# Head aggregation: copying finished PSUM sums out once per group of four tiles instead of once per tile, with bank clears, take counts and wait values adjusted to match

A Trainium2 kernel in raw Bass, reviewed for correctness before it was run.

## The reference

~~~python
import numpy as np
import jax
import jax.numpy as jnp
def _softmax(x, axis=-1):
    return jax.nn.softmax(x, axis=axis)
def _gelu(x):
    return jax.nn.gelu(x, approximate=True)
def _silu(x):
    return jax.nn.silu(x)
def _sigmoid(x):
    return jax.nn.sigmoid(x)
def _layernorm(x, axis=-1, eps=1e-05):
    m = jnp.mean(x, axis=axis, keepdims=True)
    v = jnp.var(x, axis=axis, keepdims=True)
    return (x - m) / jnp.sqrt(v + eps)
def _scatter_add(tgt, idx, src, axis=0):
    return tgt.at[idx].add(src)
def _segment_sum(src, seg, n):
    return jax.ops.segment_sum(src, seg, n)
kernel_name = 'mk_gnn_ffn_d1_gnn_r8_c108a9'
def setup_inputs(seed: int=0):
    np.random.seed(seed)
    _w = jnp.asarray
    def _rec_inputs():
        import jax
        import jax.numpy as jnp
        _gk = jax.random.key(seed)
        x = -0.0003713 + 1 * jax.random.normal(jax.random.fold_in(_gk, 1), (6250, 256), jnp.float32)
        _s = jax.random.randint(jax.random.fold_in(_gk, 2), (100000,), 0, 6250, jnp.int32)
        _d = jax.random.randint(jax.random.fold_in(_gk, 3), (100000,), 0, 6250, jnp.int32)
        _loop = jnp.arange(6250, dtype=jnp.int32)
        src = jnp.concatenate([_s, _d, _loop])
        dst = jnp.concatenate([_d, _s, _loop])
        _o = jnp.argsort(dst, stable=True)
        src = src[_o]
        dst = dst[_o]
        return (x, src, dst)
    x, src, dst = _rec_inputs()
    def _L0_gnn_setup():
        import jax, jax.numpy as jnp
        import numpy as np
        ALPHA = 0.2
        LN_EPS = 1e-05
        def _gat_layer(x, src, dst, W, b, a, g, beta, N, concat):
            h = x @ W.T + b
            d = W.shape[0]
            s_src = h @ a[:d]
            s_dst = h @ a[d:]
            score = s_src[src] + s_dst[dst]
            e = jnp.exp(-jax.nn.leaky_relu(score, ALPHA))
            h_prime = jax.ops.segment_sum(e[:, None] * h[dst], src, num_segments=N)
            mu = jnp.mean(h_prime, axis=-1, keepdims=True)
            var = jnp.var(h_prime, axis=-1, keepdims=True)
            h_prime = (h_prime - mu) * jax.lax.rsqrt(var + LN_EPS) * g + beta
            return jax.nn.elu(h_prime) if concat else h_prime
        key = jax.random.key(seed)
        ks = jax.random.split(key, 13)
        N, E, F, D, H = (6250, 100000, 256, 64, 8)
        S = 0.02
        inp = {'embeds': jax.random.normal(ks[0], (N, F), dtype=jnp.float32), 'W_heads': jax.random.normal(ks[1], (H, D, F), dtype=jnp.float32) * S, 'b_heads': jax.random.normal(ks[2], (H, D), dtype=jnp.float32) * S, 'a_heads': jax.random.normal(ks[3], (H, 2 * D), dtype=jnp.float32) * S, 'g_heads': jnp.ones((H, D), dtype=jnp.float32), 'beta_heads': jnp.zeros((H, D), dtype=jnp.float32), 'W_out': jax.random.normal(ks[4], (F, D * H), dtype=jnp.float32) * S, 'b_out': jax.random.normal(ks[5], (F,), dtype=jnp.float32) * S, 'a_out': jax.random.normal(ks[6], (2 * F,), dtype=jnp.float32) * S, 'g_out': jnp.ones((F,), dtype=jnp.float32), 'beta_out': jnp.zeros((F,), dtype=jnp.float32), 'edge_index': jax.random.randint(ks[7], (2, E), 0, N, dtype=jnp.int32)}
        return inp
    _L0_gnn_all = _L0_gnn_setup()
    _L0_gnn_in = {k: v for k, v in _L0_gnn_all.items() if k in ('W_heads', 'b_heads', 'a_heads', 'g_heads', 'beta_heads', 'W_out', 'b_out', 'a_out', 'g_out', 'beta_out')}
    del _L0_gnn_all
    def _L0_ffn_setup():
        import jax, jax.numpy as jnp
        import numpy as np
        NUM_EXPERTS = 8
        TOP_K = 2
        B, S, D = (8, 1024, 256)
        def _moe(tokens, router_w, w1, b1, w2, b2):
            N = tokens.shape[0]
            E = router_w.shape[0]
            logits = tokens.astype(jnp.float32) @ router_w.astype(jnp.float32).T
            probs = jax.nn.softmax(logits, axis=-1)
            rw, re = jax.lax.top_k(probs, TOP_K)
            if TOP_K > 1:
                rw = rw / jnp.maximum(rw.sum(-1, keepdims=True), 1e-12)
            rw = rw.astype(tokens.dtype)
            combine = jnp.zeros((N, E), tokens.dtype).at[jnp.arange(N)[:, None], re].set(rw)
            out = tokens
            for e in range(E):
                h = jax.nn.gelu(tokens @ w1[e] + b1[e], approximate=False)
                y = h @ w2[e] + b2[e]
                out = out + combine[:, e:e + 1] * y
            return out
        key = jax.random.key(seed)
        ks = jax.random.split(key, 4)
        scale = 1.0 / np.sqrt(D).astype(np.float32)
        return {'input_embeddings': jax.random.normal(ks[0], (B, S, D), jnp.float32), 'router_w': jax.random.normal(ks[1], (NUM_EXPERTS, D), jnp.float32) * scale, 'w1': jax.random.normal(ks[2], (NUM_EXPERTS, D, D), jnp.float32) * scale, 'b1': jnp.zeros((NUM_EXPERTS, D), jnp.float32), 'w2': jax.random.normal(ks[3], (NUM_EXPERTS, D, D), jnp.float32) * scale, 'b2': jnp.zeros((NUM_EXPERTS, D), jnp.float32)}
    _L0_ffn_all = _L0_ffn_setup()
    _L0_ffn_in = {k: v for k, v in _L0_ffn_all.items() if k in ('router_w', 'w1', 'b1', 'w2', 'b2')}
    del _L0_ffn_all
    return {'x': x, 'src': src, 'dst': dst, 'L0_gnn_W_heads': _L0_gnn_in['W_heads'], 'L0_gnn_b_heads': _L0_gnn_in['b_heads'], 'L0_gnn_a_heads': _L0_gnn_in['a_heads'], 'L0_gnn_g_heads': _L0_gnn_in['g_heads'], 'L0_gnn_beta_heads': _L0_gnn_in['beta_heads'], 'L0_gnn_W_out': _L0_gnn_in['W_out'], 'L0_gnn_b_out': _L0_gnn_in['b_out'], 'L0_gnn_a_out': _L0_gnn_in['a_out'], 'L0_gnn_g_out': _L0_gnn_in['g_out'], 'L0_gnn_beta_out': _L0_gnn_in['beta_out'], 'L0_ffn_router_w': _L0_ffn_in['router_w'], 'L0_ffn_w1': _L0_ffn_in['w1'], 'L0_ffn_b1': _L0_ffn_in['b1'], 'L0_ffn_w2': _L0_ffn_in['w2'], 'L0_ffn_b2': _L0_ffn_in['b2']}
def reference(x, src, dst, L0_gnn_W_heads, L0_gnn_b_heads, L0_gnn_a_heads, L0_gnn_g_heads, L0_gnn_beta_heads, L0_gnn_W_out, L0_gnn_b_out, L0_gnn_a_out, L0_gnn_g_out, L0_gnn_beta_out, L0_ffn_router_w, L0_ffn_w1, L0_ffn_b1, L0_ffn_w2, L0_ffn_b2):
    import jax
    import jax.numpy as jnp
    def _L0_gnn_ref(embeds, W_heads, b_heads, a_heads, g_heads, beta_heads, W_out, b_out, a_out, g_out, beta_out, edge_index):
        import jax, jax.numpy as jnp
        import numpy as np
        ALPHA = 0.2
        LN_EPS = 1e-05
        def _gat_layer(x, src, dst, W, b, a, g, beta, N, concat):
            h = x @ W.T + b
            d = W.shape[0]
            s_src = h @ a[:d]
            s_dst = h @ a[d:]
            score = s_src[src] + s_dst[dst]
            e = jnp.exp(-jax.nn.leaky_relu(score, ALPHA))
            h_prime = jax.ops.segment_sum(e[:, None] * h[dst], src, num_segments=N)
            mu = jnp.mean(h_prime, axis=-1, keepdims=True)
            var = jnp.var(h_prime, axis=-1, keepdims=True)
            h_prime = (h_prime - mu) * jax.lax.rsqrt(var + LN_EPS) * g + beta
            return jax.nn.elu(h_prime) if concat else h_prime
        N = embeds.shape[0]
        src, dst = (edge_index[0], edge_index[1])
        H = W_heads.shape[0]
        heads = [_gat_layer(embeds, src, dst, W_heads[i], b_heads[i], a_heads[i], g_heads[i], beta_heads[i], N, concat=True) for i in range(H)]
        x = jnp.concatenate(heads, axis=1)
        out = _gat_layer(x, src, dst, W_out, b_out, a_out, g_out, beta_out, N, concat=False)
        return jax.nn.elu(out)
    def _L0_ffn_ref(input_embeddings, router_w, w1, b1, w2, b2):
        import jax, jax.numpy as jnp
        import numpy as np
        NUM_EXPERTS = 8
        TOP_K = 2
        B, S, D = (8, 1024, 256)
        def _moe(tokens, router_w, w1, b1, w2, b2):
            N = tokens.shape[0]
            E = router_w.shape[0]
            logits = tokens.astype(jnp.float32) @ router_w.astype(jnp.float32).T
            probs = jax.nn.softmax(logits, axis=-1)
            rw, re = jax.lax.top_k(probs, TOP_K)
            if TOP_K > 1:
                rw = rw / jnp.maximum(rw.sum(-1, keepdims=True), 1e-12)
            rw = rw.astype(tokens.dtype)
            combine = jnp.zeros((N, E), tokens.dtype).at[jnp.arange(N)[:, None], re].set(rw)
            out = tokens
            for e in range(E):
                h = jax.nn.gelu(tokens @ w1[e] + b1[e], approximate=False)
                y = h @ w2[e] + b2[e]
                out = out + combine[:, e:e + 1] * y
            return out
        b, s, d = input_embeddings.shape
        tokens = input_embeddings.reshape(b * s, d)
        return _moe(tokens, router_w, w1, b1, w2, b2).reshape(b, s, d)
    edge_index = jnp.stack([src, dst])
    x = x + _L0_gnn_ref(_layernorm(x, axis=-1), L0_gnn_W_heads, L0_gnn_b_heads, L0_gnn_a_heads, L0_gnn_g_heads, L0_gnn_beta_heads, L0_gnn_W_out, L0_gnn_b_out, L0_gnn_a_out, L0_gnn_g_out, L0_gnn_beta_out, edge_index)
    x = x + _L0_ffn_ref(_layernorm(x, axis=-1)[None], L0_ffn_router_w, L0_ffn_w1, L0_ffn_b1, L0_ffn_w2, L0_ffn_b2)[0]
    return x
_drawn_inputs = setup_inputs
def setup_inputs(seed=0):
    import zlib
    import numpy as np
    out = dict(_drawn_inputs(seed))
    spreads = {'L0_gnn_g_heads': (1.0, 0.2),
     'L0_gnn_beta_heads': (0.0, 0.1),
     'L0_gnn_g_out': (1.0, 0.2),
     'L0_gnn_beta_out': (0.0, 0.1),
     'L0_ffn_b1': (0.0, 0.381),
     'L0_ffn_b2': (0.0, 0.1)}
    factors = {}
    for name, (base, spread) in spreads.items():
        noise = np.random.default_rng([zlib.crc32(name.encode()), seed]).standard_normal(out[name].shape)
        drawn = base * np.exp(spread * noise) if base else spread * noise
        out[name] = jnp.asarray(drawn.astype(out[name].dtype))
    for name, factor in factors.items():
        out[name] = (out[name] * factor).astype(out[name].dtype)
    return out
~~~

## The kernel before

This version passed the check below.

Parts that the change does not touch are left out, as marked.

~~~python
import concourse.bass as bass
from concourse import mybir
from contextlib import ExitStack
FP32 = mybir.dt.float32
BF16 = mybir.dt.bfloat16
FP16 = mybir.dt.float16
I32 = mybir.dt.int32
U16 = mybir.dt.uint16
U32 = mybir.dt.uint32
ALU = mybir.AluOpType
ACT = mybir.ActivationFunctionType
AX = mybir.AxisListType
P = 128
NODES = 6250
FEAT = 256
HEADS = 8
HDIM = 64
HD = HEADS * HDIM
EDGES = 206250
EXPERTS = 8
LN_EPS = 1e-5
SLOPE = 0.2
NB = max(n for n in range(1, P + 1) if NODES % n == 0)
BLOCKS = NODES // NB
CHUNK_BLOCKS = 10
CHUNKS = BLOCKS // CHUNK_BLOCKS
assert CHUNKS * CHUNK_BLOCKS == BLOCKS and CHUNK_BLOCKS % 2 == 0 and BLOCKS % 2 == 0 and BLOCKS <= 64
EP = max(p for p in range(1, P + 1) if EDGES % p == 0)
ECOLS = EDGES // EP
EVEN = 112
assert EVEN % 16 == 0 and EVEN < min(NB, EP)
PARTS = 6
PCOLS = ECOLS // PARTS
assert PARTS * PCOLS == ECOLS
PART_TILES = (EP * PCOLS + 2 * (P - 1) * BLOCKS) // P
GROUP = 4
HALVES = 2
MOST_TILES = (EDGES + P * BLOCKS) // P
LANE_GROUPS = 2
STEPS = -(-MOST_TILES // (GROUP * LANE_GROUPS)) * GROUP * LANE_GROUPS
COLS = -(-STEPS // P) * P
GROUPS = STEPS // GROUP
LANE_RING = 2
LANE_CHUNKS = GROUPS // LANE_GROUPS
assert LANE_CHUNKS * LANE_GROUPS == GROUPS
PIECES = 3
DST_LOW = 1024
MAGIC = 1.5 * 2.0 ** 23
TILE_SHIFT = P.bit_length() - 1
assert 1 << TILE_SHIFT == P
SUM_BANKS = 4
assert SUM_BANKS & (SUM_BANKS - 1) == 0
NOWHERES = 2
NOWHERE = 100000.0
NO_NODE = 1000.0
HEADS_RING, OUT_RING = 6, 9
assert LANE_CHUNKS % LANE_RING == 0
EXP_SET = "natural_log_exp_and_others"
ROW1 = HD + HEADS
ROW2 = FEAT + 4
class Chain:
    def __init__(self, eng, sem, base=0):
        self.eng, self.sem, self.base, self.n = eng, sem, base, 0
    def mark(self, ins):
        ins.then_inc(self.sem, 1)
        self.n += 1
    def wait(self):
        self.eng.wait_ge(self.sem, self.base + self.n)
def column(ap, width):
    return ap.unsqueeze(2).to_broadcast([ap.shape[0], ap.shape[1], width])
def middle(ap, count):
    return ap.unsqueeze(1).to_broadcast([ap.shape[0], count, ap.shape[1]])
class Beside:
# ... lines 74 to 83 left out
class Stage:
    def __init__(self, nc, ctx, sems, name):
        self.nc, self.ctx, self.sems, self.name = nc, ctx, sems, name
    def sb(self, name, shape, dt=FP32):
        return self.ctx.enter_context(self.nc.sbuf_tensor(f"{self.name}_{name}", shape, dt))
    def ps(self, name, shape, dt=FP32):
        return self.ctx.enter_context(self.nc.psum_tensor(f"{self.name}_{name}", shape, dt))
    def sem(self, name):
        return self.sems.enter_context(self.nc.semaphore(f"{self.name}_{name}"))
    def block(self):
        return self.ctx.enter_context(self.nc.Block())
def constants(nc, ctx, sems):
# ... lines 96 to 117 left out
def project_heads(nc, ctx, sems, k, x, w_heads, b_heads, a_heads, table1, s_src1, banks, spare):
    st = Stage(nc, ctx, sems, "proj")
    KF, OUT = FEAT // P, 2 * HEADS
    ROWS = 3
# ... lines 122 to 179 left out
    def vector():
# ... lines 181 to 184 left out
        for c in range(CHUNKS):
# ... lines 186 to 197 left out
            seq.wait()
            dve.scalar_tensor_tensor(within[:, :], apart[:, :], FEAT / 4.0, within[:, :], ALU.mult, ALU.add).then_inc(s["var_ready"], 1)
            yield max(0, begins(first) - 10)
            dve.wait_ge(s["std_ready"], c + 1)
# ... lines 202 to 204 left out
    def scalar():
# ... lines 206 to 209 left out
        act.dma_start(w_rows[:, :, :], flat_w).then_inc(s["w_loaded"], 16)
        act.dma_start(b_col[:, :], flat_b.rearrange("(q p) -> p q", p=P), allow_slow_non_contiguous=True).then_inc(s["b_loaded"], 16)
        act.dma_start(b_row[:, 0:HD], flat_b.partition_broadcast(P)).then_inc(s["b_loaded"], 16)
        act.wait_ge(s["a_zeroed"], 1)
        PER_COLUMN = P // HDIM
        flat_a = a_cols[:, :, :].rearrange("p q o -> p (q o)")
        for odd in range(PER_COLUMN):
            at = slice(odd * HDIM, (odd + 1) * HDIM)
            for side in range(2):
                first = side * HEADS + odd
                act.dma_start(flat_a[at, first:first + (HD // P - 1) * (OUT + PER_COLUMN) + 1:OUT + PER_COLUMN],
                              a_heads[odd::PER_COLUMN, side * HDIM:(side + 1) * HDIM].rearrange("q d -> d q"),
                              allow_slow_non_contiguous=True).then_inc(s["a_loaded"], 16)
        yield 1
        act.wait_ge(s["w_turned"], 1)
        for f in range(KF):
            act.activation(w_t[:, f, :], wide_ps[:, f, :], ACT.Copy).then_inc(s["w_kept"], 1)
        act.wait_ge(s["wa_made"], 1)
        for f in range(KF):
            act.activation(wa[:, f, :], small_ps[:, f, 0:OUT], ACT.Copy)
        act.wait_ge(s["b_loaded"], 32)
        act.activation(b_src[:, :], ps_t[:, 0:HEADS], ACT.Copy)
        act.activation(b_row[:, HD:ROW1], ps_t[:, HEADS:OUT], ACT.Copy).then_inc(s["wa_kept"], 1)
        def steps():
            for c in range(CHUNKS):
# ... lines 235 to 239 left out
        for when, (what, n) in sorted(steps(), key=lambda one: one[0]):
            yield when
            if what == "spread":
                act.wait_ge(s["var_ready"], n + 1)
                act.activation(within[:, :], within[:, :], ACT.Sqrt, bias=k["eps"][0:NB, :], scale=1.0 / FEAT).then_inc(s["std_ready"], 1)
            elif what == "normal":
                c, at = n // CHUNK_BLOCKS, n % CHUNK_BLOCKS
# ... lines 247 to 251 left out
            elif what == "turn":
                act.wait_ge(s["turned"], n + 1)
                if n >= 2:
                    act.wait_ge(s["scored"], n - 1)
                act.activation(normed_t[:, n % 2, :, :], turned_ps, ACT.Copy).then_inc(s["turn_kept"], 1)
            else:
                if n == 0:
# ... lines 259 to 263 left out
                act.activation(rows[0:NB, n % ROWS, HD:ROW1], ps_s[0:NB, HEADS:OUT], ACT.Copy)
                act.activation(s_src1[0:NB, n, :], ps_s[0:NB, 0:HEADS], ACT.Copy).then_inc(s["rows_kept"], 1)
    def tensor():
        pe = nc.tensor
# ... lines 268 to 312 left out
PART_TIME, COPY_TIME = 164, 60
# ... lines 314 to 317 left out
def sort_edges(nc, sems, k, src, dst, node_of, local_of, step_info, first_row, lane_rows, projection):
    with ExitStack() as ctx:
        st = Stage(nc, ctx, sems, "sort")
        PAIRS = BLOCKS // 2
        RANKS = 2
# ... lines 323 to 331 left out
        X_AT = -(-BLOCKS * PCOLS // 16) * 16
# ... lines 333 to 375 left out
        SLOTS = 5
        COLUMNS = 25
        assert PCOLS % COLUMNS == 0 and COLUMNS % SLOTS == 0
        SCALED = (1, 3, 4)
        LANES_AHEAD = 5
# ... lines 381 to 386 left out
        TB = -(-PART_TILES // P)
        packed_t = st.sb("packed_t", [P, PARTS, TB, 2, P], FP16)
        reached = st.sb("reached", [P, 2, PART_TILES])
        SWEEPS = PCOLS // COLUMNS
        EVACUATED, TURNED, TURNS_OUT = 1, 2, 4
        assert TURNS_OUT < SWEEPS and TB <= 4
        step_of = st.sb("step_of", [P, PARTS * TB])
        QUARTER = COLS // 4
# ... lines 395 to 472 left out
        def _(dve):
# ... lines 474 to 624 left out
            last, here = flags[:, 0, 0:STEPS], flags[:, 1, 0:STEPS]
            def by_group(row):
                return row.rearrange("p (g j) -> p g j", j=GROUP)
            def numbers_of(row):
                return step_info[row:row + 1, :].rearrange("p (g k j) -> p g k j", k=2, j=GROUP)
            def bank_of(info, block):
                return nc.vector.tensor_scalar(info, by_group(block), SUM_BANKS - 1, 9, ALU.bitwise_and, ALU.logical_shift_left)
            def bank_numbers():
# ... lines 633 to 646 left out
                yield
                seq.mark(nc.vector.tensor_scalar(turn_i, blocks, 1.0, None, ALU.add))
                yield
                spread = here.rearrange("p (g a b) -> p g a b", a=GROUP // NOWHERES, b=NOWHERES)
                place = numbers_of(32)[:, :, 1, :].rearrange("p g (a b) -> p g a b", b=NOWHERES)
                seq.mark(nc.vector.tensor_tensor(spread, blocks.rearrange("p (g a b) -> p g a b", a=GROUP // NOWHERES, b=NOWHERES),
                                                 nowhere, ALU.subtract))
                yield
                seq.wait()
                seq.mark(bank_of(numbers_of(64)[:, :, 1, :], turn_i))
                yield
                seq.mark(nc.vector.tensor_tensor(here, here, last, ALU.mult))
                yield
                seq.wait()
                seq.mark(nc.vector.tensor_tensor(place, spread, nowhere, ALU.add))
            numbers_of_banks = bank_numbers()
            dve.wait_ge(s["step_made"], 1)
            for n in range(PARTS * TB):
                w = min(P, PART_TILES - n % TB * P)
                if n >= 2:
                    dve.wait_ge(s["route_used"], n - 1)
                nc.vector.tensor_scalar(route[0:w, n % 2, :], count_all_h[0:w, :], step_of[0:w, n:n + 1], None,
                                        ALU.is_equal).then_inc(s["route_made"], 1)
                if n >= 1:
                    next(numbers_of_banks, None)
                if n % 4 == 3:
                    next(numbers_of_banks, None)
            dve.wait_ge(s["route_used"], PARTS * TB)
            for _ in numbers_of_banks:
                pass
            for half, ps in enumerate((ps_a, ps_b)):
# ... lines 678 to 694 left out
        def _(act):
# ... lines 696 to 699 left out
            act.wait_ge(s["laid_out"], 1)
            nc.scalar.activation(row_of[:, :, :], column(row_at[:, :], P), ACT.Copy).then_inc(s["row_ready"], 1)
            for part in range(PARTS):
                extra.upto(keyed_at(part, BLOCKS - 1))
                act.wait_ge(s["numbered"], part + 1)
                nc.scalar.activation(total[:, :], ps_d[:, 0, 0:PCOLS], ACT.Copy).then_inc(s["totals_out"], 1)
            extra.upto(None)
            act.wait_ge(s["step_made"], 1)
            act.wait_ge(s["row_ready"], 1)
            for q in range(4):
                of_step = (ps_c, ps_d)[q // 2][:, q % 2, 0:QUARTER]
                at, n = q * QUARTER, min(QUARTER, STEPS - q * QUARTER)
                nc.scalar.activation(step_info[0:1, at:at + n], of_step[32:33, 0:n], ACT.Copy)
                nc.scalar.activation(block_row[:, 1 + at:1 + at + n], of_step[0:1, 0:n], ACT.Copy, bias=-1.0).then_inc(s["block_known"], 1)
            def scale_columns(part, first, last):
                for n in range(part * PCOLS + first * COLUMNS, part * PCOLS + last * COLUMNS):
                    slot, value_at = n % SLOTS, slice(n, n + 1)
# ... lines 717 to 723 left out
            def take_sums(part):
# ... lines 725 to 727 left out
                nc.scalar.activation(packed[:, 0, :], ps_a[:, part % 2, 0:PART_TILES], ACT.Copy, scale=1.0 / 16)
                nc.scalar.activation(packed[:, 1, :], ps_b[:, part % 2, 0:PART_TILES], ACT.Copy, scale=64.0).then_inc(s["packed_made"], 1)
            def take_turned(part):
                act.wait_ge(s["packed_turned"], (part + 1) * TB)
                for t in range(TB):
                    w = min(P, PART_TILES - t * P)
                    nc.scalar.activation(packed_t[0:w, part, t, :, :], ps_c[0:w, t // 2, t % 2 * 2 * P:(t % 2 + 1) * 2 * P]
                                         .rearrange("p (n l) -> p n l", l=P), ACT.Copy).then_inc(s["turn_out"], 1)
            scale_columns(0, 0, SWEEPS)
            for part in range(1, PARTS):
# ... lines 738 to 750 left out
        def _(pe):
# ... lines 752 to 793 left out
            pe.wait_ge(s["is_keyed"], 1)
            nc.tensor.matmul(ps_a[:, 1, 0:P], ones[:, 0:P], size_diag[:, :], start=True, stop=True).then_inc(s["is_spread"], 1)
            pe.wait_ge(s["is_compared"], 1)
            nc.tensor.matmul(ps_a[:, 0, 0:2], is_before[:, :], tiles_and_one[:, :], start=True, stop=True).then_inc(s["prefixed"], 1)
            pe.wait_ge(s["is_compared"], 2)
            nc.tensor.matmul(ps_a[0:1, 1, 0:BLOCKS], block_id[:, :], at_rank[:, :], start=True, stop=True).then_inc(s["picked"], 1)
            pe.wait_ge(s["counted"], PARTS + 1)
            nc.tensor.matmul(ps_a[:, 0, 0:PARTS], step_back[:, :], shift[:, :], start=True, stop=True)\
# ... lines 802 to 807 left out
            ins.then_inc(s["step_made"], 1)
            def sweep_columns(part, first, last):
                for n in range(part * PCOLS + first * COLUMNS, part * PCOLS + last * COLUMNS):
                    slot = n % SLOTS
# ... lines 812 to 854 left out
            pe.wait_ge(s["turn_out"], PARTS * TB)
            for n in range(PARTS * TB):
                w = min(P, PART_TILES - n % TB * P)
                pe.wait_ge(s["route_made"], n + 1)
                for number in range(2):
                    for q in range(4):
                        ins = nc.tensor.matmul((ps_a, ps_b)[q // 2][:, q % 2, 0:QUARTER], packed_t[0:w, n // TB, n % TB, number, :],
                                               route[0:w, n % 2, q * QUARTER:(q + 1) * QUARTER],
                                               start=n == number == 0, stop=n == PARTS * TB - 1 and number == 1)
                ins.then_inc(s["route_used"], 1)
            pe.wait_ge(s["local_made"], 1)
            for t in range(COLS // P):
                ins = nc.tensor.transpose((ps_c, ps_d)[t // 8][:, t // 4 % 2, t % 4 * P:(t % 4 + 1) * P],
                                          local_of[:, t * P:(t + 1) * P], k["ident"][:, :])
            ins.then_inc(s["local_turned"], 1)
def done_by(rank):
    return STEPS if rank == BLOCKS - 1 else MOST_TILES * (rank + 1) // BLOCKS
AHEAD = 2
LATE = 4
ADDED_LATE = 3
LATE_OUT = LATE + 2 * GROUP
EACH_TURN = {"zeroed": 1, "split": 4, "is_split": 1, "hot_made": GROUPS, "turn_made": GROUPS, "scored": GROUPS, "reduced": GROUPS,
             "added": GROUPS, "leaky": GROUPS, "is_weight": GROUPS, "brought": GROUPS, "ready": STEPS, "summed": STEPS, "taken": STEPS}
def aggregate_heads(nc, sems, k, s, gathered, lanes_in, table, s_src, node_of, local_of, step_info, lane_rows, sums_of, beside):
    with ExitStack() as ctx:
        st = Stage(nc, ctx, sems, "heads")
        row, width, heads = ROW1, HD, HEADS
        RING = HEADS_RING
        HOTS = 3
        TURNS = 3
        SCORE_AHEAD = AHEAD + 1
        TURN_AHEAD = SCORE_AHEAD + 1
        IDS = 4
        rows = st.sb("rows", [P, RING, GROUP, row])
        hot = st.sb("hot", [P, HOTS, GROUP, P])
        hot_t = st.sb("hot_t", [P, TURNS, GROUP * P], BF16)
        lanes = st.sb("lanes", [P, LANE_RING, LANE_GROUPS * GROUP * P], BF16)
        pieces = st.sb("pieces", [P, BLOCKS, PIECES, heads], BF16)
# ... lines 893 to 902 left out
        EACH = PIECES * heads
        SCORES_BEHIND = 1
# ... lines 905 to 913 left out
                first, count = n * LANE_GROUPS * GROUP, LANE_GROUPS * GROUP
                sp.dma_start(lanes[:, n % LANE_RING, :],
                             lane_rows[first:first + count, :].rearrange("s l -> (s l)").partition_broadcast(P))\
                    .then_inc(lanes_in[n % LANE_RING], 16)
            extra.upto(None)
        @block.gpsimd
        def _(pool):
            for g in range(GROUPS):
                for j in range(GROUP):
                    step = g * GROUP + j
                    if g >= RING and j % 2 == 0:
                        pool.wait_ge(s["summed"], (g - RING) * GROUP + j + 2)
                    nc.gpsimd.indirect_dma_start(
                        out=rows[:, g % RING, j, :], out_offset=None, in_=table[:, :],
                        in_offset=bass.IndirectOffsetOnAxis(ap=node_of[:, step:step + 1], axis=0)).then_inc(gathered[g % RING], 16)
        def flush_info(g, engine):
            _, found = nc.values_load_multi_w_load_instructions(
                step_info[32:33, g * 2 * GROUP:(g + 1) * 2 * GROUP], engines=(engine,), min_val=0,
                max_val=SUM_BANKS * 512, skip_runtime_bounds_check_because="the sort writes them within bounds")
            bank = [nc.s_assert_within(v, 0, (SUM_BANKS - 1) * 512, skip_runtime_bounds_check_because="a bank") for v in found[0:GROUP]]
            place = [nc.s_assert_within(v, 0, BLOCKS + NOWHERES - 1, skip_runtime_bounds_check_because="a block or none")
                     for v in found[GROUP:2 * GROUP]]
            return bank + place
        @block.vector
        def _(dve):
            seq = Chain(dve, s["split"])
            extra = Beside(*(work() for work in works["vector"]))
            def make_turn(g):
                n, part = g // LANE_GROUPS, g % LANE_GROUPS
                dve.wait_ge(lanes_in[n % LANE_RING], 16 * (n // LANE_RING + 1))
                if g >= TURNS:
# ... lines 945 to 948 left out
            def make_hot(g):
                if g >= HOTS:
                    dve.wait_ge(s["summed"], (g - HOTS + 1) * GROUP)
                nc.vector.tensor_tensor(hot[:, g % HOTS, :, :], middle(iota[:, :], GROUP),
                                        column(local_of[:, g * GROUP:(g + 1) * GROUP], P), ALU.is_equal)\
# ... lines 954 to 959 left out
            def add_target(g):
                dve.wait_ge(gathered[g % RING], (g // RING + 1) * 16 * GROUP)
                dve.wait_ge(s["reduced"], g + 1)
                nc.vector.tensor_tensor(score[:, g % 3, :, :], score[:, g % 3, :, :],
                                        rows[:, g % RING, :, width:width + heads], ALU.add).then_inc(s["added"], 1)
            def make_leaky(g):
                dve.wait_ge(s["added"], g + 1)
                flat = score[:, g % 3, :, :].rearrange("p j h -> p (j h)")
                nc.vector.scalar_tensor_tensor(flat, flat, SLOPE, flat, ALU.mult, ALU.max).then_inc(s["leaky"], 1)
            def weigh(g, j):
                by_head = rows[:, g % RING, j, 0:width].rearrange("p (h d) -> p h d", h=heads)
                nc.vector.tensor_tensor(by_head, by_head, column(near[:, g % 2, j, :], width // heads), ALU.mult)\
                    .then_inc(s["ready"], 1)
            nc.vector.memset(zeros[:, :], 0.0).then_inc(s["zeroed"], 1)
            nc.vector.tensor_copy(iota[:, :], k["iota"][:, :])
            seq.mark(nc.vector.tensor_copy(pieces[:, :, 0, :], s_src[:, :, :]))
# ... lines 976 to 992 left out
            for g in range(GROUPS):
                dve.wait_ge(s["is_weight"], g + 1)
                nc.vector.tensor_copy(near[:, g % 2, :, :], weight[:, g % 3, :, :]).then_inc(s["brought"], 1)
                if g + AHEAD < GROUPS:
                    reduce_pieces(g + AHEAD)
                dve.wait_ge(s["brought"], g + 1)
                weigh(g, 0)
                if g + AHEAD < GROUPS:
# ... lines 1001 to 1010 left out
                weigh(g, 3)
                if g + AHEAD < GROUPS:
                    make_hot(g + AHEAD)
                extra.upto(g * GROUP + 3)
            extra.upto(None)
        @block.scalar
        def _(act):
            def make_weight(g):
                act.wait_ge(s["leaky"], g + 1)
                nc.scalar.activation(weight[:, g % 3, :, :], score[:, g % 3, :, :], ACT.Exp, scale=-1.0)\
                    .then_inc(s["is_weight"], 1)
            extra = Beside(*(work() for work in works["scalar"]))
            act.preload_act_table_set(EXP_SET)
            for g in range(AHEAD):
                make_weight(g)
            for g in range(GROUPS):
                info = flush_info(g, mybir.EngineType.Activation)
                for j in range(GROUP):
                    step, bank, place = g * GROUP + j, info[j], info[GROUP + j]
                    act.wait_ge(s["summed"], step + 1)
                    if step >= NOWHERES:
                        act.wait_ge(s["taken"], step - NOWHERES + 1)
                    nc.scalar.activation(sums_of[:, bass.ds(place * width, width)], banks[:, bass.ds(bank, width)], ACT.Copy)\
                        .then_inc(s["taken"], 1)
                    if j == 1 and g + AHEAD < GROUPS:
                        make_weight(g + AHEAD)
                    extra.upto(step)
            extra.upto(None)
        @block.tensor
        def _(pe):
            pe.wait_ge(s["zeroed"], 1)
            for b in range(SUM_BANKS):
                for q in range(4):
                    nc.tensor.matmul(banks[:, b * 512 + q * P:b * 512 + (q + 1) * P], zeros[:, :], zeros[:, :], start=True, stop=True)
            pe.wait_ge(s["is_split"], 1)
            blocks = {}
            def source_scores(g):
                if g % IDS == 0:
                    first, count = g * GROUP, min(IDS, GROUPS - g) * GROUP
                    _, found = nc.values_load_multi_w_load_instructions(
                        step_info[0:1, first:first + count], engines=(mybir.EngineType.PE,), min_val=0, max_val=BLOCKS - 1,
                        skip_runtime_bounds_check_because="the sort writes them within bounds")
                    blocks["now"] = [nc.s_assert_within(v, 0, BLOCKS - 1, skip_runtime_bounds_check_because="a block") for v in found]
                pe.wait_ge(s["turn_made"], g + 1)
                if g:
                    pe.wait_ge(s["reduced"], g)
                flat = pieces[:, :, :, :].rearrange("p b c h -> p (b c h)")
                for j in range(GROUP):
                    of = blocks["now"][g % IDS * GROUP + j]
                    ins = nc.tensor.matmul(ps_s[:, j * EACH:(j + 1) * EACH], hot_t[:, g % TURNS, j * P:(j + 1) * P],
                                           flat[:, bass.ds(of * EACH, EACH)], start=True, stop=True)
                ins.then_inc(s["scored"], 1)
            def bank_info(g):
                _, found = nc.values_load_multi_w_load_instructions(
                    step_info[64:65, g * 2 * GROUP:(g + 1) * 2 * GROUP], engines=(mybir.EngineType.PE,), min_val=0,
                    max_val=(SUM_BANKS - 1) * 512, skip_runtime_bounds_check_because="the sort writes them within bounds")
                return found
            extra = Beside(*(work() for work in works["tensor"]))
            for g in range(SCORE_AHEAD):
                source_scores(g)
            for g in range(GROUPS):
                info = bank_info(g)
                pe.wait_ge(s["hot_made"], g + 1)
                for j in range(GROUP):
                    step = g * GROUP + j
                    if step >= SUM_BANKS - 1:
                        pe.wait_ge(s["taken"], step - SUM_BANKS + 2)
                    nc.tensor.matmul(banks[:, bass.ds(info[GROUP + j], 2)], zeros[:, :], zeros[:, 0:2],
                                     start=True, stop=True, skip_group_check=True)
                    pe.wait_ge(s["ready"], step + 1)
                    nc.tensor.matmul(banks[:, bass.ds(info[j], width)], hot[:, g % HOTS, j, :], rows[:, g % RING, j, 0:width],
                                     start=False, stop=True, skip_group_check=True).then_inc(s["summed"], 1)
                    if j == SCORES_BEHIND and g + SCORE_AHEAD < GROUPS:
                        source_scores(g + SCORE_AHEAD)
                    extra.upto(step)
            extra.upto(None)
def aggregate_out(nc, sems, k, s, gathered, lanes_in, table, s_src, node_of, local_of, step_info, lane_rows, sums_of, beside, loads):
    with ExitStack() as ctx:
        st = Stage(nc, ctx, sems, "out")
        RING, HOTS, TURNS, BANKS = OUT_RING, 6, 10, 3
        BATCH, LEAD = 4, 6
        BATCHES = GROUPS // BATCH
        assert BATCHES * BATCH == GROUPS
        TURN_AHEAD = LEAD + BATCH
# ... lines 1095 to 1110 left out
        block = st.block()
        def block_ids(engine, first_group):
            first, count = first_group * GROUP, min(BATCH, GROUPS - first_group) * GROUP
            _, found = nc.values_load_multi_w_load_instructions(
# ... lines 1115 to 1134 left out
        def _(pool):
            for g in range(GROUPS):
                for j in range(GROUP):
                    step = g * GROUP + j
                    if g >= RING and j % HALVES == 0:
                        pool.wait_ge(s["summed"], base["summed"] + (g - RING) * GROUP + j + HALVES)
                    nc.gpsimd.indirect_dma_start(
                        out=rows[:, g % RING, j, :], out_offset=None, in_=table[:, :],
                        in_offset=bass.IndirectOffsetOnAxis(ap=node_of[:, step:step + 1], axis=0)).then_inc(gathered[g % RING], 16)
        @block.vector
        def _(dve):
# ... lines 1146 to 1161 left out
            def add_target(g):
                dve.wait_ge(gathered[g % RING], gathered_base[g % RING] + (g // RING + 1) * 16 * GROUP)
                dve.wait_ge(s["reduced"], base["reduced"] + g // BATCH + 1)
                nc.vector.tensor_tensor(score[:, g % 3, :], picked[:, g // BATCH % 2, g % BATCH * GROUP:(g % BATCH + 1) * GROUP],
                                        rows[:, g % RING, :, FEAT], ALU.add).then_inc(s["added"], 1)
            def make_leaky(g):
                dve.wait_ge(s["added"], base["added"] + g + 1)
                nc.vector.scalar_tensor_tensor(score[:, g % 3, :], score[:, g % 3, :], SLOPE, score[:, g % 3, :], ALU.mult, ALU.max)\
                    .then_inc(s["leaky"], 1)
            def weigh(g, j):
                step = g * GROUP + j
                nc.vector.tensor_scalar(hot[:, g % HOTS, j, :], k["iota"][:, :], local_of[:, step:step + 1],
                                        weight[:, g % 3, j:j + 1], ALU.is_equal, ALU.mult).then_inc(s["ready"], 1)
            def add_bank(run):
                for step in range(run * HALVES, (run + 1) * HALVES):
# ... lines 1177 to 1179 left out
                    if step % HALVES == 0:
                        dve.wait_ge(s["summed"], base["summed"] + (run + 1) * HALVES)
                    if step:
                        dve.wait_ge(s["taken"], base["taken"] + step)
                    here = sums_of[:, bass.ds(place * FEAT, FEAT)]
                    nc.vector.tensor_tensor(here, banks[:, run % BANKS, step % HALVES, :], here, ALU.add).then_inc(s["taken"], 1)
            seq.mark(nc.vector.tensor_copy(pieces[:, :, 0], s_src[:, :]))
            seq.wait()
# ... lines 1188 to 1194 left out
            for g in range(TURN_AHEAD):
                make_turn(g)
            nc.vector.memset(sums_of[:, :], 0.0).then_inc(s["zeroed"], 1)
            reduce_pieces(0)
            for g in range(AHEAD):
# ... lines 1200 to 1202 left out
            for g in range(GROUPS + 2):
                if g < GROUPS:
                    dve.wait_ge(s["is_weight"], base["is_weight"] + g + 1)
                    if g >= HOTS:
                        dve.wait_ge(s["summed"], base["summed"] + (g - HOTS + 1) * GROUP)
                    weigh(g, 0)
                if (g + AHEAD + 1) % BATCH == 0 and g + AHEAD + 1 < GROUPS:
# ... lines 1210 to 1232 left out
        def _(act):
            def make_weight(g):
                act.wait_ge(s["leaky"], base["leaky"] + g + 1)
                nc.scalar.activation(weight[:, g % 3, :], score[:, g % 3, :], ACT.Exp, scale=-1.0).then_inc(s["is_weight"], 1)
            extra = Beside(*(work() for work in works["scalar"]))
            act.preload_act_table_set(EXP_SET)
# ... lines 1239 to 1247 left out
        def _(pe):
# ... lines 1249 to 1263 left out
            for g in range(GROUPS):
                for j in range(GROUP):
                    step, run = g * GROUP + j, (g * GROUP + j) // HALVES
                    if step % HALVES == 0 and run >= BANKS:
                        pe.wait_ge(s["taken"], base["taken"] + (run - BANKS + 1) * HALVES)
                    pe.wait_ge(s["ready"], base["ready"] + step + 1)
                    nc.tensor.matmul(banks[:, run % BANKS, step % HALVES, :], hot[:, g % HOTS, j, :], rows[:, g % RING, j, 0:FEAT],
                                     start=True, stop=True).then_inc(s["summed"], 1)
                    if j == 0 and (g + LEAD) % BATCH == 0 and g + LEAD < GROUPS:
                        source_scores((g + LEAD) // BATCH)
                    extra.upto(step)
            extra.upto(None)
def project_out(nc, ctx, sems, k, taken, src_split, s_src1, sums1, g_heads, beta_heads, w_out, b_out, a_out, first_row, table2, s_src2):
    st = Stage(nc, ctx, sems, "mid")
    OUT = FEAT + 2
    RQ, KQ = FEAT // P, HD // P
    FRONT = KQ * NB
    SHARES = 4
# ... lines 1282 to 1299 left out
    def sync():
# ... lines 1301 to 1307 left out
        yield 4
        sp.dma_start(b_col[:, :], b_out.rearrange("(q p) -> p q", p=P), allow_slow_non_contiguous=True).then_inc(s["b_loaded"], 16)
        sp.wait_ge(src_split, 1)
        sp.dma_start(b_row[:, 0:FEAT], b_out.partition_broadcast(P)).then_inc(s["b_loaded"], 16)
# ... lines 1312 to 1314 left out
        for rank in range(BLOCKS):
# ... lines 1316 to 1320 left out
            for at in (slice(0, EVEN), slice(EVEN, NB)):
                sp.dma_start(table2[bass.ds(first + at.start, at.stop - at.start), :], rows[at, :]).then_inc(s["stored"], 16)
        yield STEPS + LATE + 44
        sp.wait_ge(s["stored"], 32 * BLOCKS)
    def vector():
# ... lines 1326 to 1331 left out
        yield 21
        dve.wait_ge(s["wa_made"], 1)
        dve.memset(ones, 1.0).then_inc(s["ones_made"], 1)
        yield 28
        dve.wait_ge(s["row_made"], 1)
        seq.mark(dve.tensor_tensor(b_row[:, 0:FEAT], b_row[:, 0:FEAT], ps_h[:, 0:FEAT], ALU.subtract))
        seq.mark(dve.tensor_copy(b_row[:, FEAT:OUT], ps_u[:, 2 * KQ:2 * KQ + 2]))
        seq.wait()
        seq.mark(dve.memset(rows[:, FEAT + 1:ROW2], 0.0))
        dve.tensor_tensor(b_row[:, FEAT:OUT], b_row[:, FEAT:OUT], ps_h[:, FEAT:OUT], ALU.subtract).then_inc(s["row_known"], 1)
        dve.wait_ge(s["row_known"], 1)
        seq.wait()
        for rank in range(BLOCKS):
            done = done_by(rank) + LATE
            yield done + 3
            dve.wait_ge(taken, done_by(rank))
            for h in range(HEADS):
                seq.mark(dve.bn_stats(stats[:, h, :], sums1[0:NB, rank * HD + h * HDIM:rank * HD + (h + 1) * HDIM]))
            seq.wait()
            yield done + 4
            seq.mark(dve.tensor_tensor(mean[:, :], stats[:, :, 1], stats[:, :, 4], ALU.add))
            seq.mark(dve.tensor_tensor(apart[:, :], stats[:, :, 1], stats[:, :, 4], ALU.subtract))
            seq.mark(dve.tensor_tensor(within[:, :], stats[:, :, 2], stats[:, :, 5], ALU.add))
            seq.wait()
            seq.mark(dve.tensor_tensor(apart[:, :], apart[:, :], apart[:, :], ALU.mult))
            seq.mark(dve.tensor_scalar(mean[:, :], mean[:, :], 0.5, None, ALU.mult))
            seq.wait()
            dve.scalar_tensor_tensor(within[:, :], apart[:, :], HDIM / 4.0, within[:, :], ALU.mult, ALU.add)\
                .then_inc(s["var_ready"], 1)
            yield done + 10
            dve.wait_ge(s["is_root"], rank + 1)
# ... lines 1363 to 1375 left out
            dve.wait_ge(s["is_power"], rank + 1)
            dve.scalar_tensor_tensor(powers, powers, 1.0, by_q, ALU.min, ALU.add).then_inc(s["is_elu"], 1)
            yield done + 31
            dve.wait_ge(s["products"], rank + 1)
# ... lines 1380 to 1384 left out
    def scalar():
        act, seq = nc.scalar, Chain(nc.scalar, s["act_seq"])
        yield 14
        act.wait_ge(s["w_turned"], 1)
        act.activation(w_t[:, 0:2, 0:FEAT], ps_t[:, :].rearrange("p (q o) -> p q o", o=FEAT), ACT.Copy).then_inc(s["w_kept"], 1)
        yield 15
        act.activation(w_t[:, 2:4, 0:FEAT], ps_h[:, :].rearrange("p (q o) -> p q o", o=FEAT), ACT.Copy).then_inc(s["w_kept"], 1)
        yield 20
        act.wait_ge(s["wa_made"], 1)
        act.activation(w_t[:, :, FEAT:OUT], ps_u[:, 0:2 * KQ].rearrange("p (q o) -> p q o", o=2), ACT.Copy).then_inc(s["wa_kept"], 1)
        act.wait_ge(s["g_loaded"], 32)
        for rank in range(BLOCKS):
# ... lines 1397 to 1470 left out
def experts(nc, ctx, sems, k, taken, loaded, weights_loaded, s_src1, sums2, x, g_out, beta_out, router_w, w1_sb, b1, w2_sb, b2, first_row, out):
    st = Stage(nc, ctx, sems, "moe")
    KQ = FEAT // P
    PAIRS, PAIR = BLOCKS // 2, 2 * NB
    LAST_EXPERT = PAIRS * EXPERTS - 1
# ... lines 1476 to 1517 left out
    def sync():
# ... lines 1519 to 1538 left out
        for q in range(KQ):
            sp.dma_start(b1_col[:, :, q], b1[:, q * P:(q + 1) * P].rearrange("e p -> p e"),
                         allow_slow_non_contiguous=True).then_inc(s["b_loaded"], 16)
        for rank in range(BLOCKS):
            yield max(8, done_by(rank) - 20)
# ... lines 1544 to 1785 left out
def build(nc, t):
    with ExitStack() as ctx, ExitStack() as sems:
# ... lines 1788 to 1795 left out
        table1 = nc.dram_tensor("table1", [NODES, ROW1], FP32, kind="Internal").ap()
        table2 = nc.dram_tensor("table2", [NODES, ROW2], FP32, kind="Internal").ap()
        lane_rows = nc.dram_tensor("lane_rows", [COLS, P], BF16, kind="Internal").ap()
# ... lines 1799 to 1806 left out
        with ExitStack() as heads:
            sums1 = heads.enter_context(nc.sbuf_tensor("sums1", [P, (BLOCKS + NOWHERES) * HD], FP32))
# ... lines 1809 to 1822 left out
def kernel(**inputs):
# ... lines 1824 to 1828 left out
    for name, value in inputs.items():
        arrays[f"in_{name}"] = a = np.ascontiguousarray(value)
        tensors[name] = nc.dram_tensor(f"in_{name}", a.shape, mybir.dt.from_np(a.dtype), kind="ExternalInput").ap()
    tensors["out"] = nc.dram_tensor("out", (NODES, FEAT), FP32, kind="ExternalOutput").ap()
# ... lines 1833 to 1835 left out
~~~

## The change

The heads stage copied a PSUM bank to `sums_of` after every edge tile, although most copies went to a dummy slot. Blocks are ranked by size, so after `ALONE` groups every remaining block has at least four tiles and at most one block can end in a group. From there ScalarE takes one bank per group, and TensorE clears the next block's bank once per group, from group 42 on waiting only for takes three groups back. The sort writes one destination per group, `takes_by` converts steps into takes for every waiter, and `LATE` grows to cover the later take.

~~~diff
--- before.py
+++ after.py
@@ -50,8 +50,10 @@
 assert 1 << TILE_SHIFT == P
 SUM_BANKS = 4
 assert SUM_BANKS & (SUM_BANKS - 1) == 0
 NOWHERES = 2
+ALONE = -(-3 * BLOCKS // GROUP)
+BACK = 3
 NOWHERE = 100000.0
 NO_NODE = 1000.0
 HEADS_RING, OUT_RING = 6, 9
 assert LANE_CHUNKS % LANE_RING == 0
@@ -658,8 +660,20 @@
                 seq.mark(nc.vector.tensor_tensor(here, here, last, ALU.mult))
                 yield
                 seq.wait()
                 seq.mark(nc.vector.tensor_tensor(place, spread, nowhere, ALU.add))
+                yield
+                firsts, nexts = by_group(blocks)[:, :, 0], by_group(block_row[:, 1 + GROUP:STEPS + 1])[:, :, 0]
+                ended, taken_to = flags[:, 0, 0:GROUPS], flags[:, 0, GROUPS:2 * GROUPS]
+                seq.mark(nc.vector.tensor_tensor(ended[:, 0:GROUPS - 1], firsts[:, 0:GROUPS - 1], nexts, ALU.not_equal))
+                seq.mark(nc.vector.memset(ended[:, GROUPS - 1:GROUPS], 1.0))
+                yield
+                seq.wait()
+                seq.mark(nc.vector.scalar_tensor_tensor(taken_to, firsts, -float(BLOCKS), ended, ALU.add, ALU.mult))
+                yield
+                seq.wait()
+                seq.mark(nc.vector.tensor_scalar(numbers_of(32)[:, ALONE:GROUPS, 1, 0], taken_to[:, ALONE:GROUPS], float(BLOCKS), None,
+                                                 ALU.add))
             numbers_of_banks = bank_numbers()
             dve.wait_ge(s["step_made"], 1)
             for n in range(PARTS * TB):
                 w = min(P, PART_TILES - n % TB * P)
@@ -866,16 +880,18 @@
             for t in range(COLS // P):
                 ins = nc.tensor.transpose((ps_c, ps_d)[t // 8][:, t // 4 % 2, t % 4 * P:(t % 4 + 1) * P],
                                           local_of[:, t * P:(t + 1) * P], k["ident"][:, :])
             ins.then_inc(s["local_turned"], 1)
+def takes_by(step):
+    return min(step, ALONE * GROUP) + max(0, -(-step // GROUP) - ALONE)
 def done_by(rank):
     return STEPS if rank == BLOCKS - 1 else MOST_TILES * (rank + 1) // BLOCKS
 AHEAD = 2
-LATE = 4
+LATE = 8
 ADDED_LATE = 3
 LATE_OUT = LATE + 2 * GROUP
 EACH_TURN = {"zeroed": 1, "split": 4, "is_split": 1, "hot_made": GROUPS, "turn_made": GROUPS, "scored": GROUPS, "reduced": GROUPS,
-             "added": GROUPS, "leaky": GROUPS, "is_weight": GROUPS, "brought": GROUPS, "ready": STEPS, "summed": STEPS, "taken": STEPS}
+             "added": GROUPS, "leaky": GROUPS, "is_weight": GROUPS, "brought": GROUPS, "ready": STEPS, "summed": STEPS, "taken": takes_by(STEPS)}
 def aggregate_heads(nc, sems, k, s, gathered, lanes_in, table, s_src, node_of, local_of, step_info, lane_rows, sums_of, beside):
     with ExitStack() as ctx:
         st = Stage(nc, ctx, sems, "heads")
         row, width, heads = ROW1, HD, HEADS
@@ -925,8 +941,14 @@
                         pool.wait_ge(s["summed"], (g - RING) * GROUP + j + 2)
                     nc.gpsimd.indirect_dma_start(
                         out=rows[:, g % RING, j, :], out_offset=None, in_=table[:, :],
                         in_offset=bass.IndirectOffsetOnAxis(ap=node_of[:, step:step + 1], axis=0)).then_inc(gathered[g % RING], 16)
+        def take_info(g, engine):
+            _, (bank, place) = nc.values_load_multi_w_load_instructions(
+                step_info[32:33, g * 2 * GROUP + GROUP - 1:g * 2 * GROUP + GROUP + 1], engines=(engine,), min_val=0,
+                max_val=SUM_BANKS * 512, skip_runtime_bounds_check_because="the sort writes them within bounds")
+            return (nc.s_assert_within(bank, 0, (SUM_BANKS - 1) * 512, skip_runtime_bounds_check_because="a bank"),
+                    nc.s_assert_within(place, 0, BLOCKS + NOWHERES - 1, skip_runtime_bounds_check_because="a block or none"))
         def flush_info(g, engine):
             _, found = nc.values_load_multi_w_load_instructions(
                 step_info[32:33, g * 2 * GROUP:(g + 1) * 2 * GROUP], engines=(engine,), min_val=0,
                 max_val=SUM_BANKS * 512, skip_runtime_bounds_check_because="the sort writes them within bounds")
@@ -1022,20 +1044,31 @@
             extra = Beside(*(work() for work in works["scalar"]))
             act.preload_act_table_set(EXP_SET)
             for g in range(AHEAD):
                 make_weight(g)
-            for g in range(GROUPS):
+            for g in range(ALONE):
                 info = flush_info(g, mybir.EngineType.Activation)
                 for j in range(GROUP):
                     step, bank, place = g * GROUP + j, info[j], info[GROUP + j]
                     act.wait_ge(s["summed"], step + 1)
                     if step >= NOWHERES:
                         act.wait_ge(s["taken"], step - NOWHERES + 1)
                     nc.scalar.activation(sums_of[:, bass.ds(place * width, width)], banks[:, bass.ds(bank, width)], ACT.Copy)\
                         .then_inc(s["taken"], 1)
-                    if j == 1 and g + AHEAD < GROUPS:
+                    if j == 1:
                         make_weight(g + AHEAD)
                     extra.upto(step)
+            for g in range(ALONE, GROUPS):
+                if g + AHEAD < GROUPS:
+                    make_weight(g + AHEAD)
+                for j in range(GROUP - 1):
+                    extra.upto(g * GROUP + j)
+                bank, place = take_info(g, mybir.EngineType.Activation)
+                act.wait_ge(s["summed"], (g + 1) * GROUP)
+                act.wait_ge(s["taken"], takes_by(g * GROUP))
+                nc.scalar.activation(sums_of[:, bass.ds(place * width, width)], banks[:, bass.ds(bank, width)], ACT.Copy)\
+                    .then_inc(s["taken"], 1)
+                extra.upto(g * GROUP + GROUP - 1)
             extra.upto(None)
         @block.tensor
         def _(pe):
             pe.wait_ge(s["zeroed"], 1)
@@ -1059,25 +1092,32 @@
                     of = blocks["now"][g % IDS * GROUP + j]
                     ins = nc.tensor.matmul(ps_s[:, j * EACH:(j + 1) * EACH], hot_t[:, g % TURNS, j * P:(j + 1) * P],
                                            flat[:, bass.ds(of * EACH, EACH)], start=True, stop=True)
                 ins.then_inc(s["scored"], 1)
-            def bank_info(g):
+            def bank_info(first, count):
                 _, found = nc.values_load_multi_w_load_instructions(
-                    step_info[64:65, g * 2 * GROUP:(g + 1) * 2 * GROUP], engines=(mybir.EngineType.PE,), min_val=0,
+                    step_info[64:65, first:first + count], engines=(mybir.EngineType.PE,), min_val=0,
                     max_val=(SUM_BANKS - 1) * 512, skip_runtime_bounds_check_because="the sort writes them within bounds")
                 return found
             extra = Beside(*(work() for work in works["tensor"]))
             for g in range(SCORE_AHEAD):
                 source_scores(g)
             for g in range(GROUPS):
-                info = bank_info(g)
+                if g < ALONE:
+                    info = bank_info(g * 2 * GROUP, 2 * GROUP)
+                else:
+                    empty, *info = bank_info(g * 2 * GROUP - 1, 1 + GROUP)
+                    pe.wait_ge(s["taken"], takes_by((g if g < ALONE + BACK + 1 else g - BACK + 1) * GROUP))
+                    nc.tensor.matmul(banks[:, bass.ds(empty, 2)], zeros[:, :], zeros[:, 0:2],
+                                     start=True, stop=True, skip_group_check=True)
                 pe.wait_ge(s["hot_made"], g + 1)
                 for j in range(GROUP):
                     step = g * GROUP + j
-                    if step >= SUM_BANKS - 1:
-                        pe.wait_ge(s["taken"], step - SUM_BANKS + 2)
-                    nc.tensor.matmul(banks[:, bass.ds(info[GROUP + j], 2)], zeros[:, :], zeros[:, 0:2],
-                                     start=True, stop=True, skip_group_check=True)
+                    if g < ALONE:
+                        if step >= SUM_BANKS - 1:
+                            pe.wait_ge(s["taken"], step - SUM_BANKS + 2)
+                        nc.tensor.matmul(banks[:, bass.ds(info[GROUP + j], 2)], zeros[:, :], zeros[:, 0:2],
+                                         start=True, stop=True, skip_group_check=True)
                     pe.wait_ge(s["ready"], step + 1)
                     nc.tensor.matmul(banks[:, bass.ds(info[j], width)], hot[:, g % HOTS, j, :], rows[:, g % RING, j, 0:width],
                                      start=False, stop=True, skip_group_check=True).then_inc(s["summed"], 1)
                     if j == SCORES_BEHIND and g + SCORE_AHEAD < GROUPS:
@@ -1343,9 +1383,9 @@
         seq.wait()
         for rank in range(BLOCKS):
             done = done_by(rank) + LATE
             yield done + 3
-            dve.wait_ge(taken, done_by(rank))
+            dve.wait_ge(taken, takes_by(done_by(rank)))
             for h in range(HEADS):
                 seq.mark(dve.bn_stats(stats[:, h, :], sums1[0:NB, rank * HD + h * HDIM:rank * HD + (h + 1) * HDIM]))
             seq.wait()
             yield done + 4
~~~

## The check

The check is the build for the chip, then a run in the instruction-level simulator with its race detector on. The run must end, and the outputs must be finite and agree with the reference within bounds. The ways it can end:

A. it passes
B. a data race: two accesses to the same memory (SBUF, PSUM or DRAM) that nothing orders, a PSUM bank conflict among them
C. a semaphore race: a wait that different increments can meet, or an increment or clear that is not ordered with a wait and can change what the wait sees
D. deadlock or hang: instructions wait on each other for ever, whether the build finds the cycle, the simulator stops, or the run times out
E. NaN or inf turns up in an output or on the way
F. wrong values: finite, but they differ from the reference by more than the check allows
G. a read of memory that was never written or still holds another tile's data, or an access out of bounds
H. the build refuses the kernel: no space, an operand or instruction that the hardware rules do not allow, or a check of the builder such as low-precision accumulation
I. the chip stops the program with an error

## The review, before the run

Numbers: BLOCKS=50, STEPS=1664, GROUPS=416, ALONE=38 (152 steps).

**Bank against destination (least trusted).** `take_info` reads row 32 at `g*8+3` and `g*8+4`: the bank entry of tile 3 and the new place.
- The place is `firsts` when it differs from `nexts`, otherwise 50. If block A ends at tile 0 of the group, tile 3 belongs to A+1. A bank entry holding tile 3's own block would therefore store the wrong sum.
- The code that fills this entry is left out, but the old version constrains it. There PE at step s waited only for `step - SUM_BANKS + 2` takes, so the takes of s-1 and s-2 could overlap its writes.
- Reading the running block's own bank would have raced. Block+1 was being cleared. Block+2 could be cleared while the take of s-2 was in flight.
- Only block-1 for a tile that does not end its block, and the block itself for one that does, passes the old check. That is the last block ended, so tile 3's entry names A in all four alignments.

**One end per group.** Every block has self loops, so it has at least one tile. Blocks of three tiles or fewer fill at most 150 steps, and `done_by` relies on ascending sizes. A block starting inside a group from 38 on therefore runs into the next group.

**PE against ACT on the banks.** Let A be the block of step 4g-1.
- PE clears A+1 through entry `g*8-1` of row 64 (tile 3's block+1), then writes A and A+1.
- For g≥42 it waits for `takes_by((g-2)*4)`, so takes through g-3 are done. A-3, the old tenant of that bank, ended no later than step 4g-10, in group g-3 or earlier.
- Takes g-2 and g-1 may be in flight. Take g-2 reads A-1 or A-2. Take g-1 reads A-1, or A only when A ended at step 4g-1 and PE now writes only A+1. The banks are distinct modulo 4.
- Groups 38 to 41 wait for every earlier take.
- The Trainium skill's PSUM page says a first matmul clears a whole bank's written bits in the quadrants it covers. One two-column clear before the first tile is enough.

**Counts.** ACT increments `taken` 38·4 + 378 = 530 times, which equals `takes_by(1664)` and the new `EACH_TURN` entry. `takes_by(done_by(rank))` rounds up, beyond step 152, to the group holding the last tile that `done_by` allows that block. The expert stage's wait on `taken` is not shown and must use the new base.

**Reused slots.** All dummy takes now hit slot 50. `act.wait_ge(s["taken"], takes_by(g * GROUP))` orders them. From group 38 on, `make_weight(g+2)` no longer follows a wait on `summed` for tiles of group g. Its `leaky` wait still follows DVE's `brought` wait, so the `weight` slot of g-1 has been copied.

**Deadlock.** `make_weight(g+2)` needs `leaky` from DVE iteration g, which needs scores that PE issued in group g-1. PE at group g needs at most take g-1, already issued. Side work through 4g+2 runs before take g. A cycle would need DVE side work at time 4g that depends on ACT side work at the same time 4g; the visible offsets are spaced apart. DVE waits for sums at `done_by+11`, at least two groups after the take.

**Sort arithmetic.** (first−50)·ended+50 is exact. `ended` and `taken_to` overwrite `last` only after a `seq.wait()` that covers its reader. The final write to row 32 follows the full `place` write through two more waits. `nexts` has 415 groups, matching `firsts[:, 0:GROUPS-1]`. The last group is forced to end, so rank 49 is stored.

**Build.** Loads of two and five values are new lengths, but they use the same builder call and bounds.

A 80%, B 5%, C 1%, D 5%, E 1%, F 5%, G 1%, H 2%, I 0%.

Forecast: A

## The result

The version passed the check. It also gave the right result on a Trainium2 chip.

## Which parts matter

Each of these was run through the same check:

- the change without its part at lines 1026 to 1038 (from `for g in range(GROUPS):`) of the kernel before: failed with a data race ("RaceCondition: Single-core race (core 0) / WRITE(sums1) without proper synchronization with prior op WRITE(sums1) which is Activation instruction #3486, but this WRITE is only synchronized with Activation instructions through #3485. / Prior Instruction I-50412 : ACT Activation out=[dt.float32@sums1_set:R[Activation_tmp_50410][[26624, 128], [1, 512]]] in=[dt.float32@heads_banks_set:R[Activation_tmp_50404][[2048, 128], [1, 512]], 0, 1, 0] func=ActivationFunctionType.Copy  update:S[shared_agg_taken]++1")
- the change without its part at lines 1076 to 1347 (from `if step >= SUM_BANKS - 1:`) of the kernel before: was refused by the build ("IndexError: list index out of range /   line 1872, in kernel: build(nc, tensors) /   line 1851, in build: aggregate_heads(nc, sems, k, agg, gathered, lanes_in, table1, s_src1, node_of, local_of, step_info, lane_rows, sums1, project)")

## Why

**One end per group.** With `BLOCKS` = 50, `ALONE` is 38 groups, or 152 steps. `done_by` bounds a rank's end by `MOST_TILES * (rank + 1) // BLOCKS`, which fits ranks in ascending size. Blocks of three tiles or fewer then fill at most 150 steps, so every block starting later has at least four tiles. At most one block ends in a group, and one take per group is enough. A smaller `ALONE` could let two blocks end in one group and lose one sum (not run).

**Which bank, which place.** `take_info` loads entries `g*8+3` and `g*8+4` of row 32: the bank of tile 3 and the place in slot 0 of the second half. The sort writes that place as the group's first block if `nexts` differs, else 50. The lines that fill the bank entry are left out. The old PE wait implies that a tile which does not end its block named the bank of the block before. Tile 3 then names the ended block wherever in the group the end falls. Matching output supports this.

**Clear against take.** Let A be the block of step 4g-1. PE clears A+1, whose bank last held A-3. From group 42, `pe.wait_ge(s["taken"], takes_by((g if g < ALONE + BACK + 1 else g - BACK + 1) * GROUP))` requires the takes through group g-3. Where A-1 and A-2 have at least four tiles each, A having at least one, A-3 ended by step 4g-10, in group g-3 or earlier; a shorter A-1 or A-2 lies within the first 150 steps, so A-3 then ended before group g-3 as well. Takes g-2 and g-1 may still run, but they read A-2, A-1, or an A that ended at 4g-1, and PE then writes none of those banks. With blocks as short as four tiles, requiring one take fewer could let the clear meet an unfinished read (not run).

**Writes to `sums_of`.** From group 38 on, all takes that end nothing go to slot 50; the earlier ones keep their two dummy places. `act.wait_ge(s["taken"], takes_by(g * GROUP))` makes each of these takes wait for every earlier one. The first run without a part shows why the ACT loop must change with the sort. The old loop waits for `step - NOWHERES + 1`, so two neighbouring takes are unordered and need different places. The new sort puts an ending block's number in slot 0. If that block ends at tile 1, tiles 0 and 1 both write its 512 columns. That fits the report of two unordered Activation writes to `sums1`; taking this as the pair is a reading of the code.

**Counts.** ACT increments `taken` 152 + 378 = 530 times, which is `takes_by(1664)` and the `EACH_TURN` entry on which the next stage's base should rest; the line that forms the base is left out. DVE waits for `takes_by(done_by(rank))`. Left at `done_by(rank)`, the later ranks would ask for more than 530 takes and could not go on (not run).

**Second run.** With PE's inner loop as before, `info` holds four banks from group 38 on, so `info[GROUP + j]` is out of range. The build stopped there. It shows that the two halves of PE's change belong together and says nothing about bank order or the DVE wait, which was also put back.

**Sort scratch.** `ended` and `taken_to` reuse the storage of `last`. The `seq.wait()` before the `place` write covers its reader, and `for _ in numbers_of_banks` drains the added steps.

**Not settled.** No run varied `ALONE`, `BACK` or `LATE`; the margins of the first two rest on the counts above, which do not cover `LATE`. Whether `LATE` = 4 would have failed is open.

## On a chip

The Trainium skill's PSUM page says the hardware neither arbitrates nor stalls when ScalarE reads a bank quadrant that TensorE is writing but raises an error, and that a lost written bit gives wrong numbers without an error. The check counts a PSUM bank conflict as a data race and compares the outputs with the reference, and the version passed it. The version also gave the right result on a Trainium2 chip; nothing shown covers other inputs or repeated runs.

## The review in hindsight

The forecast was right. The deciding step was the bound "A-3, the old tenant of that bank, ended no later than step 4g-10, in group g-3 or earlier", set beside the wait on takes through g-3 and the list of banks that takes g-2 and g-1 may still read. The review also worked out the left-out bank entry from the old version's waits instead of assuming it, and it named `act.wait_ge(s["taken"], takes_by(g * GROUP))` as what orders the shared slot 50, although its "All dummy takes now hit slot 50" holds only from group 38 on; the first run without a part shows the race that the old, looser wait allows.

The thinnest step is the deadlock paragraph: "the visible offsets are spaced apart" compares time offsets without walking the side work's own waits. It gave deadlock 5%, which fits that doubt.

## What to carry to other kernels

When several per-step copies become one per group, recount every increment and every wait on that semaphore, and change the producer of the destinations and the consumer's loop together: here the new destinations under the old loop gave a write-write race. A wait that leaves the last two writes unordered is safe only while those two have different destinations, so check it again when the destinations change. For a ring of PSUM banks cleared ahead of use, work out from the smallest block the last take that can read the bank, dummy takes included, and compare that with the wait value.
